# A change to a kernel

A Trainium2 kernel in raw Bass. Each change is traced through the code before it is run; then its result is given, and at the end why.

## The inputs

From the reference program:

~~~python
kernel_name = 'mk_prb_d2_jaxref_r8_a8e5d1'
~~~

The reference program's inputs, by name, type and shape:

~~~text
L0_attn_x: float32 [4, 256, 256]
L0_attn_w_qkv: float32 [256, 6144]
L0_attn_w_gates: float32 [256, 16]
L0_attn_w_out: float32 [2048, 256]
L0_ffn_router_weight: float32 [16, 256]
L0_ffn_e_bias: float32 [16]
L0_ffn_w_up: float32 [16, 256, 128]
L0_ffn_w_down: float32 [16, 128, 256]
L0_ffn_shared_up: float32 [256, 512]
L0_ffn_shared_down: float32 [512, 256]
L1_attn_Wq: float32 [2048, 256]
L1_attn_Wk: float32 [2048, 256]
L1_attn_Wv: float32 [2048, 256]
L1_attn_Wo: float32 [256, 2048]
L1_ffn_router_w: float32 [8, 256]
L1_ffn_gate_w: float32 [8, 704, 256]
L1_ffn_up_w: float32 [8, 704, 256]
L1_ffn_down_w: float32 [8, 256, 704]
~~~

## The kernel

This version passes the check below. Parts that the changes do not touch are left out, as marked.

~~~python
from contextlib import ExitStack
import concourse.bass as bass
from concourse import mybir
F32 = mybir.dt.float32
F32R = mybir.dt.float32r
ALU = mybir.AluOpType
ACT = mybir.ActivationFunctionType
X_AXIS = mybir.AxisListType.X
P = 128
D = 256
KC = D // P
SEQS = 4
TILES = 8
TOK = TILES * P
HALF = TOK // 2
HEADS = 16
PAIRS = HEADS // 2
E0, SHARED, E1 = 16, 4, 8
UNITS = E0 + SHARED
FULL, TAIL = 5, 64
CH = FULL + 1
# ... lines 22 to 26 left out
EPS = 1e-5
def bass_two_layers(nc, x_d, const_d, alibi_d, qk_d, v_d, o_d, router_d, up_d, down_d, gu_d, down1_d, out_d):
    with ExitStack() as ctx:
        def sb(name, shape, dt=F32):
            return ctx.enter_context(nc.sbuf_tensor(name, shape, dt))
        def sem(name):
            return ctx.enter_context(nc.semaphore(name))
        H1 = 2 * 2 * CH * HALF
        parts = sb("parts", [P, H1 + 2 * GU + 2 * CH * D], F32R)
        def region(at, *dims):
            n = 1
            for d in dims:
                n *= d
            names = " ".join(f"a{i}" for i in range(len(dims)))
            sizes = {f"a{i}": d for i, d in enumerate(dims)}
# ... lines 42 to 50 stand in the diff
        up_w = region(H1, 2, 2, KC, P)
        down_w = region(H1 + 1024, 2, 2, D)
        xn_t = sb("xn_t", [P, 2, KC, TOK], F32R)
# ... lines 54 to 60 stand in the diff
        pr_t = sb("pr_t", [P, SEQS, 3 * P])
        qk_raw = sb("qk_raw", [P, 2, KC * 2 * P])
        v_raw = sb("v_raw", [P, KC * 2 * P])
        o_raw = sb("o_raw", [P, 2 * D])
        alibi = sb("alibi", [P, 2, 3 * P])
        up_raw = sb("up_raw", [P, 2, KC * P])
        down_raw = sb("down_raw", [P, 2, D])
        gu_raw = sb("gu_raw", [P, GU])
        down1_raw = sb("down1_raw", [P, CH * D])
        router_raw = sb("router_raw", [P, KC, 32])
        const = sb("const", [P, 608])
        ident = const[:, 0:128]
        future = const[:, 480:608]
        e_bias = const[:, 128:144]
        tri16 = const[:, 144:400].rearrange("p (a b) -> p a b", a=16)
# ... lines 76 to 84 left out
        mean_var = sb("mean_var", [P, TILES, 2])
        var_eps = sb("var_eps", [P, TILES])
        std = sb("std", [P, TILES])
        rstd = sb("rstd", [P, TILES])
        newton = sb("newton", [P, TILES])
        logits = sb("logits", [P, TILES, 32])
        sig = sb("sig", [P, TILES, 32])
        coef = sb("coef", [P, TILES, UNITS])
        small = sb("small", [P, 8, 32])
        groups = sb("groups", [P, TILES, 4])
        choice = sb("choice", [P, TILES, 16])
        rank = sb("rank", [P, TILES, 16])
# ... lines 97 to 108 stand in the diff
        v_loaded, o_loaded = sem("v_loaded"), sem("o_loaded")
        up_loaded = [sem(f"up_loaded{s}") for s in range(2)]
        down_loaded = [sem(f"down_loaded{s}") for s in range(2)]
        gu_loaded, down1_loaded = sem("gu_loaded"), sem("down1_loaded")
        qk_w_hi, qk_w_split = sem("qk_w_hi"), sem("qk_w_split")
        v_w_hi, v_w_split = sem("v_w_hi"), sem("v_w_split")
        o_w_hi, o_w_split = sem("o_w_hi"), sem("o_w_split")
        up_w_hi, up_w_split = sem("up_w_hi"), sem("up_w_split")
        down_w_hi, down_w_split = sem("down_w_hi"), sem("down_w_split")
        gu_w_hi, gu_w_split = sem("gu_w_hi"), sem("gu_w_split")
        down1_w_hi, down1_w_split = sem("down1_w_hi"), sem("down1_w_split")
        router_hi, router_split = sem("router_hi"), sem("router_split")
        dve_chain = sem("dve_chain")
        var_ready, std_ready = sem("var_ready"), sem("std_ready")
        xn_ready, xn_turned, xn_hi, xn_split = sem("xn_ready"), sem("xn_turned"), sem("xn_hi"), sem("xn_split")
        logits_done, logits_copied, logits_exp = sem("logits_done"), sem("logits_copied"), sem("logits_exp")
        qk_done, qk_copied = sem("qk_done"), sem("qk_copied")
        v_done, v_copied = sem("v_done"), sem("v_copied")
        o_done, o_added = sem("o_done"), sem("o_added")
        scores_done, scores_read = sem("scores_done"), sem("scores_read")
# ... lines 129 to 131 left out
        turned, turned_copied = sem("turned"), sem("turned_copied")
        z_done, z_hi, z_split = sem("z_done"), sem("z_hi"), sem("z_split")
        up_done, relu_done, square_done, hid_hi, hid_split = (sem("up_done"), sem("relu_done"), sem("square_done"),
                                                              sem("hid_hi"), sem("hid_split"))
        down_done, y_added = sem("down_done"), sem("y_added")
        gu_done, silu_done, mul_done, hid1_hi, hid1_split = (sem("gu_done"), sem("silu_done"), sem("mul_done"),
                                                             sem("hid1_hi"), sem("hid1_split"))
# ... lines 139 to 154 stand in the diff
                    sp.dma_start(v_raw[:, :], v_d[L][p]).then_inc(v_loaded, 16)
                def load_o(p):
                    sp.dma_start(o_raw[:, :], o_d[L][p]).then_inc(o_loaded, 16)
                def load_alibi(h, s):
                    sp.dma_start(alibi[:, s, :], alibi_d[h]).then_inc(alibi_loaded[s], 16)
                if L == 1:
# ... lines 161 to 166 stand in the diff
                    sp.wait_ge(o_w_split, PAIRS)
                    load_alibi(0, 0)
                    load_alibi(1, 1)
                load_o(0)
                if L == 0:
                    for u in range(2):
                        sp.dma_start(up_raw[:, u, :], up_d[u]).then_inc(up_loaded[u], 16)
# ... lines 174 to 215 left out
        def _(pe):
            def product(out, w, x, first, last):
                nc.tensor.matmul(out, w[1], x[0], start=first, stop=False)
                nc.tensor.matmul(out, w[0], x[1], start=False, stop=False)
                return nc.tensor.matmul(out, w[0], x[0], start=False, stop=last)
            def xn_half(kc, half):
# ... lines 222 to 248 stand in the diff
                    if j == 0:
                        pe.wait_ge(qk_w_split, head + 1)
                    if j < 2 and before is not None:
                        pe.wait_ge(before[0], before[1] + j)
# ... lines 253 to 320 left out
            def pair_steps(L, p, first=False, last=False):
# ... lines 322 to 347 left out
                if not last:
                    project_qk(L, p + 1, 0, (qk_copied, 8 * pair + 7) if first else (o_added, 4 * pair - 1),
                               (2 * pair + 1, False))
# ... lines 351 to 356 stand in the diff
                    if not first:
                        pe.wait_ge(relu_done, 2 * u + (half - 3))
                    for kc in range(KC):
# ... lines 360 to 380 stand in the diff
                        pe.wait_ge(mul_done, 12 * e + (6 * half + c - 1))
                    n = 2 if c < FULL else 1
# ... lines 383 to 390 left out
            def down1(e, half, first):
# ... lines 392 to 394 left out
                for j in range(2):
                    if not first:
                        pe.wait_ge(y1_added, 4 * e + (2 * half + j - 3))
                    for i in range(2):
                        t = 2 * j + i
                        for c in range(CH):
                            h = tuple(h1_p[:, half, k, c, t * P:(t + 1) * P] for k in range(2))
                            w = tuple(down1_w[:, k, c, :] for k in range(2))
                            last = product(psum[:, down_bank[2 * half + j], i * D:(i + 1) * D], h, w,
# ... lines 404 to 428 stand in the diff
                        up(2 * i + 1, 1, False)
                        down(2 * i, 0, False)
# ... lines 431 to 443 stand in the diff
                    with pe.Fori(1, E1 - 1) as e:
                        gate_up(e, 1, False)
# ... lines 446 to 452 left out
        def _(act):
            def hi_part(dst, src):
                return nc.scalar.activation(dst, src, ACT.Copy)
            def split_router(L):
                W = 32 if L == 0 else E1
                act.wait_ge(router_loaded, 16 * (L + 1))
                if L == 1:
                    act.wait_ge(logits_done, 1)
                hi_part(router_w[:, 0, :, 0:W], router_raw[:, :, 0:W]).then_inc(router_hi, 1)
            def split_qk(L, p, s, old):
                head = 2 * p + (L * HEADS + s)
                act.wait_ge(qk_loaded[s], 16 * p + 16 * (L * PAIRS + 1))
                if old:
                    act.wait_ge(qk_done, 4 * head - 4)
                hi_part(qk_w[:, s, 0, :, :].rearrange("p a b -> p (a b)"), qk_raw[:, s, :]).then_inc(qk_w_hi, 1)
            def split_v(L, p, old):
                pair = p + L * PAIRS
                act.wait_ge(v_loaded, 16 * pair + 16)
                if old:
                    act.wait_ge(v_done, 4 * pair)
                hi_part(v_w[:, 0, :, :].rearrange("p a b -> p (a b)"), v_raw[:, :]).then_inc(v_w_hi, 1)
            def split_o(L, p, old):
                pair = p + L * PAIRS
                act.wait_ge(o_loaded, 16 * pair + 16)
                if old:
                    act.wait_ge(o_done, 4 * pair)
                hi_part(o_w[:, 0, :, :].rearrange("p a b -> p (a b)"), o_raw[:, :]).then_inc(o_w_hi, 1)
            def split_up(u, s, old):
                act.wait_ge(up_loaded[s], 8 * u + (16 - 8 * s))
                if old:
                    act.wait_ge(up_done, 2 * u - 2)
                hi_part(up_w[:, s, 0, :, :].rearrange("p a b -> p (a b)"), up_raw[:, s, :]).then_inc(up_w_hi, 1)
            def split_down(u, s, old):
                act.wait_ge(down_loaded[s], 8 * u + (16 - 8 * s))
                if old:
                    act.wait_ge(down_done, 4 * u - 4)
                hi_part(down_w[:, s, 0, :], down_raw[:, s, :]).then_inc(down_w_hi, 1)
# ... lines 490 to 525 left out
            def take_z(head, pair, s, old):
                for j in range(2):
                    act.wait_ge(z_done, 2 * head + (j + 1))
                    if old and s == 0 and j == 0:
                        act.wait_ge(o_done, 4 * pair)
                    hi_part(z_p[:, s, 0, j * HALF:(j + 1) * HALF], psum[:, z_bank[j], :]).then_inc(z_hi, 1)
            def copy_v(pair, j):
# ... lines 533 to 540 stand in the diff
                    nc.scalar.activation(qk[:, s, j % 2, (j // 2) * HALF:(j // 2 + 1) * HALF],
# ... lines 542 to 553 stand in the diff
                exponentials(L, 2 * pair, 2)
                copy_v(pair, 1)
# ... lines 556 to 572 stand in the diff
                    for b in range(SEQS):
                        copy_turned(2 * pair + 1, b)
            def hidden(u, s):
                for half in range(2):
                    act.wait_ge(up_done, 2 * u + (half + 1))
                    nc.scalar.activation(hid[:, half, :], psum[:, up_bank[2 * s + half], :],
                                         ACT.Relu).then_inc(relu_done, 1)
# ... lines 580 to 582 left out
                for half in range(2):
                    act.wait_ge(square_done, 2 * u + (half + 1))
                    hi_part(h0_p[:, s, 0, half * HALF:(half + 1) * HALF], hid[:, half, :]).then_inc(hid_hi, 1)
            def unit(u, s, up_old, down_old, more=True):
                if more:
                    split_up(u + 1, 1 - s, up_old)
# ... lines 589 to 595 stand in the diff
                    hi_part(h1_p[0:r, half, 0, c, :], hid[0:r, c % 2, :]).then_inc(hid1_hi, 1)
                for c in range(CH):
                    act.wait_ge(gu_done, 12 * e + (6 * half + c + 1))
                    if not (first and c < 2):
                        act.wait_ge(mul_done, 12 * e + (6 * half + c - 1))
                    r = P if c < FULL else TAIL
                    nc.scalar.activation(gate_act[0:r, c % 2, :], psum[0:r, up_bank[2 * (c % 2)], :],
# ... lines 603 to 624 stand in the diff
                else:
                    nc.scalar.activation(sig[:, :, 0:E1], logits[:, :, 0:E1], ACT.Exp).then_inc(logits_exp, 1)
                pair_steps(L, 0, first=True)
# ... lines 628 to 640 stand in the diff
                        unit(2 * i, 0, True, True)
                        unit(2 * i + 1, 1, True, True)
# ... lines 643 to 654 stand in the diff
                        for k in range(3):
                            split_down1(e + 1, k, True)
                    expert_half(E1 - 1, 1, False, False)
        @block.gpsimd
        def _(pool):
            def mask(head, b):
                pool.wait_ge(scores_read, 4 * head + (b + 1))
                blocks = sc[:, b, :].rearrange("p (c k) -> p c k", c=3)[:, 0:3:2, :]
                nc.gpsimd.tensor_tensor(blocks, blocks, future.unsqueeze(1).to_broadcast([P, 2, P]),
                                        ALU.add).then_inc(masked, 1)
            pool.wait_ge(const_loaded, 16)
# ... lines 666 to 676 stand in the diff
            def link(ins):
                links[0] += 1
                ins.then_inc(dve_chain, 1)
                dve.wait_ge(dve_chain, links[0])
            def lo_part(dst, src, hi):
                return nc.vector.tensor_tensor(dst, src, hi.bitcast(F32), ALU.subtract)
            def split_router(L):
                W = 32 if L == 0 else E1
                dve.wait_ge(router_hi, L + 1)
                lo_part(router_w[:, 1, :, 0:W], router_raw[:, :, 0:W], router_w[:, 0, :, 0:W]).then_inc(router_split, 1)
            def split_qk(L, p, s):
                head = 2 * p + (L * HEADS + s)
                dve.wait_ge(qk_w_hi, head + 1)
                lo_part(qk_w[:, s, 1, :, :].rearrange("p a b -> p (a b)"), qk_raw[:, s, :],
                        qk_w[:, s, 0, :, :].rearrange("p a b -> p (a b)")).then_inc(qk_w_split, 1)
            def split_v(L, p):
                dve.wait_ge(v_w_hi, p + (L * PAIRS + 1))
                lo_part(v_w[:, 1, :, :].rearrange("p a b -> p (a b)"), v_raw[:, :],
                        v_w[:, 0, :, :].rearrange("p a b -> p (a b)")).then_inc(v_w_split, 1)
            def split_o(L, p):
                dve.wait_ge(o_w_hi, p + (L * PAIRS + 1))
                lo_part(o_w[:, 1, :, :].rearrange("p a b -> p (a b)"), o_raw[:, :],
                        o_w[:, 0, :, :].rearrange("p a b -> p (a b)")).then_inc(o_w_split, 1)
            def split_up(u, s):
                dve.wait_ge(up_w_hi, u + 1)
                lo_part(up_w[:, s, 1, :, :].rearrange("p a b -> p (a b)"), up_raw[:, s, :],
                        up_w[:, s, 0, :, :].rearrange("p a b -> p (a b)")).then_inc(up_w_split, 1)
            def split_down(u, s):
                dve.wait_ge(down_w_hi, u + 1)
                lo_part(down_w[:, s, 1, :], down_raw[:, s, :], down_w[:, s, 0, :]).then_inc(down_w_split, 1)
            def split_gu(e, c):
                at, n = c * KC * 2 * P, KC * 2 * P if c < FULL else KC * P
                dve.wait_ge(gu_w_hi, CH * e + (c + 1))
                lo_part(gu_w[:, 1, at:at + n], gu_raw[:, at:at + n], gu_w[:, 0, at:at + n]).then_inc(gu_w_split, 1)
            def split_down1(e, k):
                dve.wait_ge(down1_w_hi, 3 * e + (k + 1))
# ... lines 713 to 738 stand in the diff
                b = tie[:, 0:tiles * n * n].rearrange("p (t i j) -> p t i j", t=tiles, i=n)
                other = values.unsqueeze(2).to_broadcast(shape)
# ... lines 741 to 746 left out
            def router_scores(L):
                W = 32 if L == 0 else E1
# ... lines 749 to 756 left out
                else:
# ... lines 758 to 761 left out
                    dve.wait_ge(logits_exp, 2)
                    link(nc.vector.tensor_reduce(per_tile[:, 0, :], sig[:, :, 0:E1], X_AXIS, ALU.add))
# ... lines 764 to 770 stand in the diff
                four = choice[:, :, :].rearrange("p t (g e) -> p (t g) e", e=4)
                a, b, c, d = (four[:, :, i] for i in range(4))
# ... lines 773 to 783 left out
                rank_of(groups[:, :, :], 4, TILES, beats, ties, tri4, rank[:, :, 0:4])
                link(nc.vector.tensor_scalar(groups[:, :, :], rank[:, :, 0:4], 2.0, None, ALU.is_lt))
# ... lines 786 to 793 stand in the diff
                link(nc.vector.tensor_scalar(per_tile[:, 0, :], per_tile[:, 0, :], 1e-20, None, ALU.add))
                link(nc.vector.reciprocal(per_tile[:, 1, :], per_tile[:, 0, :]))
                link(nc.vector.tensor_tensor(coef[:, :, 0:E0], rank[:, :, :],
                                             per_tile[:, 1, :].unsqueeze(2).to_broadcast([P, TILES, E0]), ALU.mult))
            def choose1():
                rank_of(sig[:, :, 0:E1], E1, TILES, beats1, ties1, tri8, rank[:, :, 0:E1])
                link(nc.vector.tensor_scalar(rank[:, :, 0:E1], rank[:, :, 0:E1], 2.0, None, ALU.is_lt))
                link(nc.vector.tensor_tensor(coef[:, :, 0:E1], rank[:, :, 0:E1], sig[:, :, 0:E1], ALU.mult))
# ... lines 802 to 826 left out
            def softmax(L, p, s, adding=None):
# ... lines 828 to 830 left out
                def add(j):
                    if adding is not None:
                        add_out(adding, j)
                if L == 1:
                    bias_and_max(head, 0, s)
                    bias_and_max(head, 1, s)
# ... lines 837 to 848 stand in the diff
                normalise(L, head, 3, gate_at)
                add(3)
            def take_z(head, s):
                for j in range(2):
                    dve.wait_ge(z_hi, 2 * head + (j + 1))
                    cols = slice(j * HALF, (j + 1) * HALF)
                    lo_part(z_p[:, s, 1, cols], psum[:, z_bank[j], :], z_p[:, s, 0, cols]).then_inc(z_split, 1)
            def add_out(pair, j):
                dve.wait_ge(o_done, 4 * pair + (j + 1))
                x2 = x_sb[:, 2 * j:2 * j + 2, :].rearrange("p a b -> p (a b)")
                nc.vector.tensor_tensor(x2, psum[:, proj_bank[j % 2], :], x2, ALU.add).then_inc(o_added, 1)
            def pair_steps(L, p, first=False, last=False):
                pair = p + L * PAIRS
                if L == 1:
# ... lines 863 to 907 stand in the diff
                    lo_part(h1_p[0:r, half, 1, c, :], hid[0:r, c % 2, :], h1_p[0:r, half, 0, c, :]).then_inc(hid1_split, 1)
                for c in range(CH):
# ... lines 910 to 915 left out
                    else:
                        r, up_part = TAIL, psum[TAIL:2 * TAIL, b, :]
                    nc.vector.tensor_tensor(hid[0:r, c % 2, :], gate_act[0:r, c % 2, :], up_part,
# ... lines 919 to 924 stand in the diff
            def add_expert(e, half):
                for j in range(2):
                    dve.wait_ge(down1_done, 4 * e + (2 * half + j + 1))
                    for i in range(2):
                        t = 4 * half + 2 * j + i
                        last = nc.vector.scalar_tensor_tensor(
# ... lines 931 to 988 stand in the diff
                        expert_half(e + 1, 0, False)
                        add_expert(e, 1)
# ... lines 991 to 1007 left out
        qk = np.concatenate([q, k], axis=3).reshape(HEADS, P, KC * 2 * P)
# ... lines 1009 to 1047 left out
    x_d = give("x", a(L0_attn_x).reshape(TILES, P, D).transpose(1, 0, 2))
# ... lines 1049 to 1052 left out
    router_d = [give("router0", router0), give("router1", router1)]
# ... lines 1054 to 1059 left out
~~~

## The check

Each version is built for the chip and then run in the instruction-level simulator with its race detector on. The run must end, and the outputs must be finite and agree with the reference within bounds. A version can fail by a data race, a semaphore race, a deadlock, NaN or inf, wrong values, a read of memory that it has not written, or a refusal by the build. The simulator fills memory that was never written with NaN and refuses most reads of bytes that still belong to an earlier tile.

## Change 1, to the kernel above

~~~diff
--- before.py
+++ after.py
@@ -42,9 +42,9 @@
             return parts[:, at:at + n].rearrange(f"p ({names}) -> p {names}", **sizes)
         qk_w = region(0, 2, 2, KC, 2 * P)
         v_w = region(2048, 2, KC, 2 * P)
-        o_w = region(3072, 2, 2, D)
-        z_p = region(4096, 2, 2, TOK)
-        h0_p = region(8192, 2, 2, TOK)
+        h0_p = region(3072, 2, 2, TOK)
+        z_p = region(7168, 2, 2, TOK)
+        o_w = region(11264, 2, 2, D)
         h1_p = region(0, 2, 2, CH, HALF)
         gu_w = region(H1, 2, GU)
         down1_w = region(H1 + 2 * GU, 2, CH, D)
@@ -54,7 +54,7 @@
         router_w = sb("router_w", [P, 2, KC, 32], F32R)
         x_sb = sb("x_sb", [P, TILES, D])
         qk = sb("qk", [P, 2, 2, TOK])
-        xn = qk[:, :, :, :].rearrange("p a b t -> p (a b t)")[:, 0:TILES * D].rearrange("p (t d) -> p t d", t=TILES)
+        xn = qk[:, 1, :, :].rearrange("p b t -> p (b t)").rearrange("p (t d) -> p t d", t=TILES)
         v_sb = sb("v_sb", [P, TILES, 2 * P])
         sc = sb("sc", [P, SEQS, 3 * P])
         pr = sb("pr", [P, SEQS, 3 * P])
@@ -97,12 +97,12 @@
         per_tile = sb("per_tile", [P, 2, TILES])
         beats = gu_raw[:, 0:1024]
         ties = gu_raw[:, 1024:2048]
-        beats1 = sc[:, :, :].rearrange("p b c -> p (b c)")[:, 0:512]
-        ties1 = sc[:, :, :].rearrange("p b c -> p (b c)")[:, 512:1024]
+        beats1 = up_raw[:, :, :].rearrange("p a b -> p (a b)")
+        ties1 = down_raw[:, :, :].rearrange("p a b -> p (a b)")
         psum = ctx.enter_context(nc.psum_tensor("psum", [P, 8, 512], F32))
         proj_bank, score_bank, prt_bank, z_bank = (0, 1), (2, 3), (4, 5), (6, 7)
         up_bank, down_bank = (0, 1, 2, 3), (4, 5, 6, 7)
-        x_loaded, const_loaded = sem("x_loaded"), sem("const_loaded")
+        x_loaded, const_loaded = [sem(f"x_loaded{i}") for i in range(2)], sem("const_loaded")
         router_loaded = sem("router_loaded")
         qk_loaded = [sem(f"qk_loaded{s}") for s in range(2)]
         alibi_loaded = [sem(f"alibi_loaded{s}") for s in range(2)]
@@ -139,16 +139,16 @@
         down1_done, y1_added = sem("down1_done"), sem("y1_added")
         pad_zero = sem("pad_zero")
         stored = sem("stored")
+        last_jobs = [(u, 2 * half + i) for half in range(2) for u in (UNITS - 2, UNITS - 1) for i in range(2)]
         block = ctx.enter_context(nc.Block())
         @block.sync
         def _(sp):
-            sp.dma_start(x_sb[:, :, :], x_d).then_inc(x_loaded, 16)
+            for half in range(2):
+                sp.dma_start(x_sb[:, 4 * half:4 * half + 4, :],
+                             x_d[:, 4 * half:4 * half + 4, :]).then_inc(x_loaded[half], 16)
             sp.dma_start(const[:, :], const_d).then_inc(const_loaded, 16)
             for L in range(2):
                 W = 32 if L == 0 else E1
-                if L == 1:
-                    sp.wait_ge(router_split, 1)
-                sp.dma_start(router_raw[:, :, 0:W], router_d[L]).then_inc(router_loaded, 16)
                 def load_qk(h, s):
                     sp.dma_start(qk_raw[:, s, :], qk_d[L][h]).then_inc(qk_loaded[s], 16)
                 def load_v(p):
@@ -161,6 +161,7 @@
                     sp.wait_ge(qk_w_split, HEADS)
                     sp.wait_ge(v_w_split, PAIRS)
                 load_qk(0, 0)
+                sp.dma_start(router_raw[:, :, 0:W], router_d[L]).then_inc(router_loaded, 16)
                 load_v(0)
                 load_qk(1, 1)
                 if L == 1:
@@ -222,27 +223,28 @@
                 return tuple(xn_t[:, i, kc, half * HALF:(half + 1) * HALF] for i in range(2))
             def xn_tile(kc, t):
                 return tuple(xn_t[:, i, kc, t * P:(t + 1) * P] for i in range(2))
-            def turn_xn(L):
-                if L == 0:
+            def turn_xn(L, half):
+                if L == 0 and half == 0:
                     pe.wait_ge(const_loaded, 16)
-                for half in range(2):
-                    pe.wait_ge(xn_ready, TILES * L + 4 * half + 4)
-                    for kc in range(KC):
-                        for t in range(4):
-                            last = nc.tensor.transpose(psum[:, 2 + 2 * half + kc, t * P:(t + 1) * P],
-                                                       xn[:, 4 * half + t, kc * P:(kc + 1) * P], ident)
-                        last.then_inc(xn_turned, 1)
-            def router(L):
+                pe.wait_ge(xn_ready, TILES * L + 4 * half + 4)
+                for kc in range(KC):
+                    for t in range(4):
+                        last = nc.tensor.transpose(psum[:, 2 + 2 * half + kc, t * P:(t + 1) * P],
+                                                   xn[:, 4 * half + t, kc * P:(kc + 1) * P], ident)
+                    last.then_inc(xn_turned, 1)
+            def router(L, half):
                 W = 32 if L == 0 else E1
-                pe.wait_ge(router_split, L + 1)
-                for t in range(TILES):
+                if half == 0:
+                    pe.wait_ge(router_split, L + 1)
+                for t in range(4 * half, 4 * half + 4):
                     for kc in range(KC):
                         last = product(psum[:, 6, t * W:(t + 1) * W], xn_tile(kc, t),
                                        (router_w[:, 0, kc, 0:W], router_w[:, 1, kc, 0:W]), kc == 0, kc == KC - 1)
-                last.then_inc(logits_done, 1)
-            def project_qk(L, p, s, before, turning=None):
+                if half == 1:
+                    last.then_inc(logits_done, 1)
+            def project_qk(L, p, s, before, turning=None, jobs=range(4)):
                 head = 2 * p + (L * HEADS + s)
-                for j in range(4):
+                for j in jobs:
                     half, c = j // 2, j % 2
                     if turning is not None:
                         turn_probs(*turning, j)
@@ -351,6 +353,9 @@
                 else:
                     for b in range(SEQS):
                         turn_probs(2 * pair + 1, False, b)
+            def attend_last(L):
+                for b in range(SEQS):
+                    attend(L * HEADS + HEADS - 1, L * PAIRS + PAIRS - 1, 1, b, False)
             def up(u, s, first):
                 pe.wait_ge(up_w_split, u + 1)
                 for half in range(2):
@@ -360,21 +365,22 @@
                         w = tuple(up_w[:, s, i, kc, :] for i in range(2))
                         last = product(psum[:, up_bank[2 * s + half], :], w, xn_half(kc, half), kc == 0, kc == KC - 1)
                     last.then_inc(up_done, 1)
+            def down_two(u, s, j, n, first):
+                pe.wait_ge(hid_split, 2 * u + (j // 2 + 1))
+                if not first:
+                    pe.wait_ge(y_added, n - 3)
+                for i in range(2):
+                    t = 2 * j + i
+                    h = tuple(h0_p[:, s, k, t * P:(t + 1) * P] for k in range(2))
+                    last = product(psum[:, down_bank[n % 4 if isinstance(n, int) else j], i * D:(i + 1) * D],
+                                   h, (down_w[:, s, 0, :], down_w[:, s, 1, :]), True, True)
+                last.then_inc(down_done, 1)
             def down(u, s, first):
                 pe.wait_ge(down_w_split, u + 1)
                 for j in range(4):
-                    if j % 2 == 0:
-                        pe.wait_ge(hid_split, 2 * u + (j // 2 + 1))
-                    if not first:
-                        pe.wait_ge(y_added, 4 * u + (j - 3))
-                    for i in range(2):
-                        t = 2 * j + i
-                        h = tuple(h0_p[:, s, k, t * P:(t + 1) * P] for k in range(2))
-                        last = product(psum[:, down_bank[j], i * D:(i + 1) * D], h,
-                                       (down_w[:, s, 0, :], down_w[:, s, 1, :]), True, True)
-                    last.then_inc(down_done, 1)
-            def gate_up(e, half, first):
-                for c in range(CH):
+                    down_two(u, s, j, 4 * u + j, first)
+            def gate_up(e, half, first, chunks=range(CH)):
+                for c in chunks:
                     if half == 0:
                         pe.wait_ge(gu_w_split, CH * e + (c + 1))
                     if not (first and c < 2):
@@ -404,25 +410,25 @@
                                            c == 0, c == CH - 1)
                     last.then_inc(down1_done, 1)
             for L in range(2):
-                turn_xn(L)
-                pe.wait_ge(xn_split, 4 * L + 4)
-                if L == 0:
-                    project_qk(L, 0, 0, None)
-                else:
-                    project_qk(L, 0, 0, (o_added, 4 * PAIRS - 1))
-                router(L)
+                before = None if L == 0 else (o_added, 4 * PAIRS - 1)
+                for half in range(2):
+                    turn_xn(L, half)
+                    pe.wait_ge(xn_split, 4 * L + 2 * half + 2)
+                    project_qk(L, 0, 0, before, jobs=(2 * half, 2 * half + 1))
+                    router(L, half)
                 pair_steps(L, 0, first=True)
                 with pe.Fori(1, PAIRS - 1) as p:
                     pair_steps(L, p)
                 pair_steps(L, PAIRS - 1, last=True)
-                for b in range(SEQS):
-                    attend(L * HEADS + HEADS - 1, L * PAIRS + PAIRS - 1, 1, b, False)
-                project_out(L, PAIRS - 1, (o_added, 4 * (L * PAIRS + PAIRS - 1) - 1))
-                if L == 0:
+                pe.wait_ge(o_added, 4 * (L * PAIRS + PAIRS - 1))
+                if L == 0:
+                    up(0, 0, True)
+                    attend_last(L)
+                    pe.wait_ge(scores_read, 4 * HEADS)
+                    up(1, 1, True)
+                    project_out(L, PAIRS - 1, (relu_done, 1))
+                    down(0, 0, True)
                     pe.wait_ge(o_added, 4 * PAIRS)
-                    up(0, 0, True)
-                    up(1, 1, True)
-                    down(0, 0, True)
                     up(2, 0, False)
                     down(1, 1, False)
                     with pe.Fori(1, UNITS // 2 - 1) as i:
@@ -431,13 +437,19 @@
                         up(2 * i + 2, 0, False)
                         down(2 * i + 1, 1, False)
                     up(UNITS - 1, 1, False)
-                    down(UNITS - 2, 0, False)
-                    down(UNITS - 1, 1, False)
+                    pe.wait_ge(down_w_split, UNITS)
+                    for n, (u, j) in enumerate(last_jobs):
+                        down_two(u, u % 2, j, 4 * (UNITS - 2) + n, False)
                 else:
+                    gate_up(0, 0, True, chunks=(0,))
+                    attend_last(L)
+                    pe.wait_ge(scores_read, 8 * HEADS)
+                    gate_up(0, 0, True, chunks=(1,))
+                    project_out(L, PAIRS - 1, (mul_done, 1))
                     pe.wait_ge(o_added, 8 * PAIRS)
-                    gate_up(0, 0, True)
-                    pe.wait_ge(pad_zero, 1)
+                    gate_up(0, 0, True, chunks=range(2, CH))
                     gate_up(0, 1, False)
+                    pe.wait_ge(pad_zero, 2)
                     down1(0, 0, True)
                     gate_up(1, 0, False)
                     down1(0, 1, True)
@@ -533,8 +545,8 @@
                 act.wait_ge(v_done, 4 * pair + (j + 1))
                 nc.scalar.activation(v_sb[:, 2 * j:2 * j + 2, :].rearrange("p a b -> p (a b)"),
                                      psum[:, proj_bank[j % 2], :], ACT.Copy).then_inc(v_copied, 1)
-            def copy_qk(head, s, turning=None):
-                for j in range(4):
+            def copy_qk(head, s, turning=None, jobs=range(4)):
+                for j in jobs:
                     if turning is not None:
                         copy_turned(turning, j)
                     act.wait_ge(qk_done, 4 * head + (j + 1))
@@ -542,12 +554,19 @@
                                          psum[:, proj_bank[j % 2], :], ACT.Copy).then_inc(qk_copied, 1)
             def pair_steps(L, p, first=False, last=False):
                 pair = p + L * PAIRS
+                def weights0():
+                    if not last:
+                        split_qk(L, p + 1, 0, True)
+                    if not first:
+                        split_o(L, p - 1, not (isinstance(p, int) and p == 1))
+                def weights1():
+                    if not last:
+                        split_qk(L, p + 1, 1, True)
+                        split_v(L, p + 1, True)
                 if L == 0:
                     softcap(2 * pair)
-                if not last:
-                    split_qk(L, p + 1, 0, True)
-                if not first:
-                    split_o(L, p - 1, not (isinstance(p, int) and p == 1))
+                if L == 1:
+                    weights0()
                 exponentials(L, 2 * pair, 0)
                 exponentials(L, 2 * pair, 1)
                 copy_v(pair, 0)
@@ -556,17 +575,31 @@
                 copy_v(pair, 2)
                 exponentials(L, 2 * pair, 3)
                 copy_v(pair, 3)
+                if L == 0:
+                    weights0()
+                if L == 1 and last:
+                    for c in range(3):
+                        split_gu(0, c, False)
                 if not first:
                     take_z(2 * pair - 1, pair - 1, 1, False)
                 copy_qk(2 * pair + 1, 1, turning=2 * pair)
                 if L == 0:
                     softcap(2 * pair + 1)
-                if not last:
-                    split_qk(L, p + 1, 1, True)
-                    split_v(L, p + 1, True)
+                if L == 1:
+                    weights1()
                 for b in range(SEQS):
                     exponentials(L, 2 * pair + 1, b)
+                if L == 0:
+                    weights1()
+                if L == 0 and last:
+                    split_up(0, 0, False)
+                    split_up(1, 1, False)
+                if L == 1 and last:
+                    for c in range(3, CH):
+                        split_gu(0, c, False)
                 take_z(2 * pair, pair, 0, not first)
+                if last:
+                    split_o(L, p, True)
                 if not last:
                     copy_qk(2 * pair + 2, 0, turning=2 * pair + 1)
                 else:
@@ -589,7 +622,7 @@
                 act.wait_ge(hid_split, 2 * u)
                 hidden(u, s)
                 split_down(u, s, down_old)
-            def expert_half(e, half, split_next, first):
+            def expert_half(e, half, split_next, first, after_first=None):
                 def take_hi(c):
                     act.wait_ge(mul_done, 12 * e + (6 * half + c + 1))
                     r = P if c < FULL else TAIL
@@ -603,22 +636,29 @@
                                          ACT.Silu).then_inc(silu_done, 1)
                     if c > 0:
                         take_hi(c - 1)
+                    elif after_first is not None:
+                        after_first()
                     if split_next:
                         split_gu(e + 1, c, True)
                 take_hi(CH - 1)
             for L in range(2):
-                split_router(L)
-                split_qk(L, 0, 0, False)
-                split_qk(L, 0, 1, False)
-                split_v(L, 0, False)
-                act.wait_ge(var_ready, L + 1)
-                nc.scalar.activation(std[:, :], var_eps[:, :], ACT.Sqrt).then_inc(std_ready, 1)
+                end = L * HEADS + HEADS - 1
                 for half in range(2):
+                    act.wait_ge(var_ready, 2 * L + half + 1)
+                    tiles = slice(4 * half, 4 * half + 4)
+                    nc.scalar.activation(std[:, tiles], var_eps[:, tiles], ACT.Sqrt).then_inc(std_ready, 1)
+                    if half == 0:
+                        split_qk(L, 0, 0, False)
+                    else:
+                        split_router(L)
+                        copy_qk(L * HEADS, 0, jobs=(0, 1))
                     for kc in range(KC):
                         act.wait_ge(xn_turned, 4 * L + 2 * half + kc + 1)
                         hi_part(xn_t[:, 0, kc, half * HALF:(half + 1) * HALF],
                                 psum[:, 2 + 2 * half + kc, :]).then_inc(xn_hi, 1)
-                copy_qk(L * HEADS, 0)
+                split_v(L, 0, False)
+                split_qk(L, 0, 1, False)
+                copy_qk(L * HEADS, 0, jobs=(2, 3))
                 act.wait_ge(logits_copied, L + 1)
                 if L == 0:
                     nc.scalar.activation(sig[:, :, :], logits[:, :, :], ACT.Exp, scale=-1.0).then_inc(logits_exp, 1)
@@ -628,13 +668,9 @@
                 with act.Fori(1, PAIRS - 1) as p:
                     pair_steps(L, p)
                 pair_steps(L, PAIRS - 1, last=True)
-                split_o(L, PAIRS - 1, True)
-                end = L * HEADS + HEADS - 1
-                if L == 0:
-                    split_up(0, 0, False)
-                    split_up(1, 1, False)
+                if L == 0:
+                    hidden(0, 0)
                     take_z(end, PAIRS - 1, 1, False)
-                    hidden(0, 0)
                     split_down(0, 0, False)
                     unit(1, 1, True, False)
                     with act.Fori(1, UNITS // 2 - 1) as i:
@@ -643,12 +679,9 @@
                     unit(UNITS - 2, 0, True, True)
                     unit(UNITS - 1, 1, True, True, more=False)
                 else:
-                    take_z(end, 2 * PAIRS - 1, 1, False)
-                    for c in range(CH):
-                        split_gu(0, c, False)
+                    expert_half(0, 0, False, True, after_first=lambda: take_z(end, 2 * PAIRS - 1, 1, False))
                     for k in range(3):
                         split_down1(0, k, False)
-                    expert_half(0, 0, False, True)
                     with act.Fori(0, E1 - 1) as e:
                         expert_half(e, 1, True, False)
                         expert_half(e + 1, 0, False, False)
@@ -666,11 +699,9 @@
             with pool.Fori(0, HEADS) as head:
                 for b in range(SEQS):
                     mask(head, b)
-            pool.wait_ge(up_done, 2 * UNITS)
-            pool.wait_ge(o_done, 8 * PAIRS)
-            for half in range(2):
-                last = nc.gpsimd.memset(h1_p[TAIL:P, half, :, FULL, :].bitcast(F32), 0.0)
-            last.then_inc(pad_zero, 1)
+            for half, left in enumerate((v_done, o_done)):
+                pool.wait_ge(left, 8 * PAIRS)
+                nc.gpsimd.memset(h1_p[TAIL:P, half, :, FULL, :].bitcast(F32), 0.0).then_inc(pad_zero, 1)
         @block.vector
         def _(dve):
             links = [0]
@@ -713,26 +744,39 @@
                 lo_part(down1_w[:, 1, 2 * k:2 * k + 2, :].rearrange("p a b -> p (a b)"),
                         down1_raw[:, 2 * k * D:(2 * k + 2) * D],
                         down1_w[:, 0, 2 * k:2 * k + 2, :].rearrange("p a b -> p (a b)")).then_inc(down1_w_split, 1)
-            def layernorm(L):
-                for t in range(TILES):
+            def variances(L, half):
+                tiles = range(4 * half, 4 * half + 4)
+                if L == 0:
+                    dve.wait_ge(x_loaded[half], 16)
+                for t in tiles:
                     if L == 1 and t % 2 == 0:
-                        dve.wait_ge(y_added, 4 * (UNITS - 1) + t // 2 + 1)
+                        dve.wait_ge(y_added, 4 * (UNITS - 2) + last_jobs.index((UNITS - 1, t // 2)) + 1)
                     last = nc.vector.bn_stats(stats[:, t, :], x_sb[:, t, :])
                 link(last)
-                for t in range(TILES):
+                for t in tiles:
                     last = nc.vector.bn_aggr(mean_var[:, t, :], stats[:, t, :])
                 link(last)
-                link(nc.vector.tensor_scalar(var_eps[:, :], mean_var[:, :, 1], EPS, None, ALU.add))
-                nc.vector.tensor_scalar(newton[:, :], var_eps[:, :], 1.0, None, ALU.mult).then_inc(var_ready, 1)
-                dve.wait_ge(std_ready, L + 1)
-                link(nc.vector.reciprocal(rstd[:, :], std[:, :]))
-                link(nc.vector.tensor_tensor(newton[:, :], rstd[:, :], rstd[:, :], ALU.mult))
-                link(nc.vector.tensor_tensor(newton[:, :], newton[:, :], var_eps[:, :], ALU.mult))
-                link(nc.vector.tensor_scalar(newton[:, :], newton[:, :], -0.5, 1.5, ALU.mult, ALU.add))
-                link(nc.vector.tensor_tensor(rstd[:, :], rstd[:, :], newton[:, :], ALU.mult))
-                for t in range(TILES):
+                four = slice(4 * half, 4 * half + 4)
+                nc.vector.tensor_scalar(var_eps[:, four], mean_var[:, four, 1], EPS, None,
+                                        ALU.add).then_inc(var_ready, 1)
+            def normalise_x(L, half):
+                four = slice(4 * half, 4 * half + 4)
+                r, v, n = rstd[:, four], var_eps[:, four], newton[:, four]
+                dve.wait_ge(std_ready, 2 * L + half + 1)
+                link(nc.vector.reciprocal(r, std[:, four]))
+                link(nc.vector.tensor_tensor(n, r, r, ALU.mult))
+                link(nc.vector.tensor_tensor(n, n, v, ALU.mult))
+                link(nc.vector.tensor_scalar(n, n, -0.5, 1.5, ALU.mult, ALU.add))
+                link(nc.vector.tensor_tensor(r, r, n, ALU.mult))
+                for t in range(4 * half, 4 * half + 4):
                     nc.vector.tensor_scalar(xn[:, t, :], x_sb[:, t, :], mean_var[:, t, 0:1], rstd[:, t:t + 1],
                                             ALU.subtract, ALU.mult).then_inc(xn_ready, 1)
+            def split_xn(L, half):
+                for kc in range(KC):
+                    dve.wait_ge(xn_hi, 4 * L + 2 * half + kc + 1)
+                    cols = slice(half * HALF, (half + 1) * HALF)
+                    lo_part(xn_t[:, 1, kc, cols], psum[:, 2 + 2 * half + kc, :],
+                            xn_t[:, 0, kc, cols]).then_inc(xn_split, 1)
             def rank_of(values, n, tiles, ahead, tie, tri, out):
                 shape = [P, tiles, n, n]
                 a = ahead[:, 0:tiles * n * n].rearrange("p (t i j) -> p t i j", t=tiles, i=n)
@@ -764,7 +808,7 @@
                     link(nc.vector.reciprocal(per_tile[:, 1, :], per_tile[:, 0, :]))
                     link(nc.vector.tensor_tensor(sig[:, :, 0:E1], sig[:, :, 0:E1],
                                                  per_tile[:, 1, :].unsqueeze(2).to_broadcast([P, TILES, E1]), ALU.mult))
-            def choose0():
+            def choose0_groups():
                 prob = sig[:, :, 0:E0]
                 link(nc.vector.tensor_tensor(choice[:, :, :], prob,
                                              e_bias.unsqueeze(1).to_broadcast([P, TILES, E0]), ALU.add))
@@ -786,8 +830,10 @@
                 by_group = choice[:, :, :].rearrange("p t (g e) -> p t g e", e=4)
                 link(nc.vector.tensor_tensor(by_group, by_group,
                                              groups[:, :, :].unsqueeze(3).to_broadcast([P, TILES, 4, 4]), ALU.mult))
-                for t in range(0, TILES, 4):
-                    rank_of(choice[:, t:t + 4, :], E0, 4, beats, ties, tri16, rank[:, t:t + 4, :])
+            def choose0_rank(t):
+                rank_of(choice[:, t:t + 4, :], E0, 4, beats, ties, tri16, rank[:, t:t + 4, :])
+            def choose0_weights():
+                prob = sig[:, :, 0:E0]
                 link(nc.vector.tensor_scalar(rank[:, :, :], rank[:, :, :], 2.0, None, ALU.is_lt))
                 link(nc.vector.tensor_tensor(rank[:, :, :], rank[:, :, :], prob, ALU.mult))
                 link(nc.vector.tensor_reduce(per_tile[:, 0, :], rank[:, :, :], X_AXIS, ALU.add))
@@ -837,12 +883,10 @@
                 normalise(L, head, 0, gate_at)
                 if L == 1:
                     bias_and_max(head, 2, s)
-                    add(0)
+                add(0)
                 normalise(L, head, 1, gate_at)
                 if L == 1:
                     bias_and_max(head, 3, s)
-                else:
-                    add(0)
                 add(1)
                 normalise(L, head, 2, gate_at)
                 add(2)
@@ -863,45 +907,73 @@
                     clip_scores(2 * pair)
                     dve.wait_ge(alibi_loaded[0], 16 * p + 16)
                     dve.wait_ge(scores_read, 8 * pair + 4)
-                if not last:
+                    if not last:
+                        split_qk(L, p + 1, 0)
+                softmax(L, p, 0)
+                if L == 0 and not last:
                     split_qk(L, p + 1, 0)
-                softmax(L, p, 0)
                 if not first:
                     split_o(L, p - 1)
+                if L == 0 and first:
+                    choose0_groups()
+                if L == 0 and last:
+                    choose0_rank(4)
+                if L == 1 and last:
+                    for c in range(3):
+                        split_gu(0, c)
+                if not first:
                     take_z(2 * pair - 1, 1)
                 if L == 1:
                     clip_scores(2 * pair + 1)
                     dve.wait_ge(alibi_loaded[1], 16 * p + 16)
                     dve.wait_ge(scores_read, 8 * pair + 8)
-                if not last:
-                    split_qk(L, p + 1, 1)
+                    if not last:
+                        split_qk(L, p + 1, 1)
                 softmax(L, p, 1, adding=None if first else pair - 1)
                 if not last:
+                    if L == 0:
+                        split_qk(L, p + 1, 1)
                     split_v(L, p + 1)
+                if L == 0 and first:
+                    choose0_rank(0)
+                if L == 1 and first:
+                    choose1()
+                if L == 0 and last:
+                    split_up(0, 0)
+                    split_up(1, 1)
+                if L == 1 and last:
+                    for c in range(3, CH):
+                        split_gu(0, c)
                 take_z(2 * pair, 0)
+                if last:
+                    split_o(L, p)
+                if L == 0 and last:
+                    choose0_weights()
             def hidden_lo(u, s):
                 for half in range(2):
                     dve.wait_ge(hid_hi, 2 * u + (half + 1))
                     cols = slice(half * HALF, (half + 1) * HALF)
                     lo_part(h0_p[:, s, 1, cols], hid[:, half, :], h0_p[:, s, 0, cols]).then_inc(hid_split, 1)
+            def add_two(u, j, n):
+                dve.wait_ge(down_done, n + 1)
+                if not (isinstance(n, int) and n < 4):
+                    dve.wait_ge(y_added, n - 3)
+                for i in range(2):
+                    t = 2 * j + i
+                    last = nc.vector.scalar_tensor_tensor(
+                        out=x_sb[:, t, :], in0=psum[:, down_bank[n % 4 if isinstance(n, int) else j], i * D:(i + 1) * D],
+                        scalar=coef[:, t, bass.ds(u, 1)], in1=x_sb[:, t, :], op0=ALU.mult, op1=ALU.add)
+                last.then_inc(y_added, 1)
             def add_unit(u):
                 for j in range(4):
-                    dve.wait_ge(down_done, 4 * u + (j + 1))
-                    if not (isinstance(u, int) and u == 0):
-                        dve.wait_ge(y_added, 4 * u + (j - 3))
-                    for i in range(2):
-                        t = 2 * j + i
-                        last = nc.vector.scalar_tensor_tensor(
-                            out=x_sb[:, t, :], in0=psum[:, down_bank[j], i * D:(i + 1) * D],
-                            scalar=coef[:, t, bass.ds(u, 1)], in1=x_sb[:, t, :], op0=ALU.mult, op1=ALU.add)
-                    last.then_inc(y_added, 1)
+                    add_two(u, j, 4 * u + j)
             def unit(u, s, more=True):
                 if more:
                     split_up(u + 1, 1 - s)
                 hidden_lo(u, s)
                 split_down(u, s)
                 add_unit(u - 1)
-            def expert_half(e, half, split_next, first=False):
+            def expert_half(e, half, split_next, first=False, after=(None, None)):
                 def take_lo(c):
                     dve.wait_ge(hid1_hi, 12 * e + (6 * half + c + 1))
                     r = P if c < FULL else TAIL
@@ -919,6 +991,8 @@
                                             ALU.mult).then_inc(mul_done, 1)
                     if c > 0:
                         take_lo(c - 1)
+                    if c < 2 and after[c] is not None:
+                        after[c]()
                     if split_next:
                         split_gu(e + 1, c)
                 take_lo(CH - 1)
@@ -931,58 +1005,47 @@
                             out=x_sb[:, t, :], in0=psum[:, down_bank[2 * half + j], i * D:(i + 1) * D],
                             scalar=coef[:, t, bass.ds(e, 1)], in1=x_sb[:, t, :], op0=ALU.mult, op1=ALU.add)
                     last.then_inc(y1_added, 1)
-            dve.wait_ge(x_loaded, 16)
             for L in range(2):
-                if L == 0:
-                    split_router(L)
-                    split_qk(L, 0, 0)
-                    split_qk(L, 0, 1)
-                    split_v(L, 0)
-                layernorm(L)
+                variances(L, 0)
+                normalise_x(L, 0)
                 if L == 1:
-                    split_router(L)
-                    split_qk(L, 0, 0)
-                    split_qk(L, 0, 1)
-                    split_v(L, 0)
-                for half in range(2):
-                    for kc in range(KC):
-                        dve.wait_ge(xn_hi, 4 * L + 2 * half + kc + 1)
-                        cols = slice(half * HALF, (half + 1) * HALF)
-                        lo_part(xn_t[:, 1, kc, cols], psum[:, 2 + 2 * half + kc, :],
-                                xn_t[:, 0, kc, cols]).then_inc(xn_split, 1)
+                    for n in range(4, 8):
+                        add_two(*last_jobs[n], 4 * (UNITS - 2) + n)
+                variances(L, 1)
+                split_qk(L, 0, 0)
+                split_xn(L, 0)
+                normalise_x(L, 1)
+                split_router(L)
+                split_xn(L, 1)
+                split_v(L, 0)
+                split_qk(L, 0, 1)
                 router_scores(L)
                 pair_steps(L, 0, first=True)
                 with dve.Fori(1, PAIRS - 1) as p:
                     pair_steps(L, p)
                 pair_steps(L, PAIRS - 1, last=True)
-                split_o(L, PAIRS - 1)
                 end = L * HEADS + HEADS - 1
-                if L == 0:
-                    split_up(0, 0)
-                    split_up(1, 1)
+                def add_last_out():
+                    for j in range(4):
+                        add_out(L * PAIRS + PAIRS - 1, j)
+                if L == 0:
+                    hidden_lo(0, 0)
                     take_z(end, 1)
-                    choose0()
-                    for j in range(4):
-                        add_out(PAIRS - 1, j)
-                    hidden_lo(0, 0)
                     split_down(0, 0)
+                    add_last_out()
                     unit(1, 1)
                     with dve.Fori(1, UNITS // 2 - 1) as i:
                         unit(2 * i, 0)
                         unit(2 * i + 1, 1)
                     unit(UNITS - 2, 0)
-                    unit(UNITS - 1, 1, more=False)
-                    add_unit(UNITS - 1)
+                    hidden_lo(UNITS - 1, 1)
+                    split_down(UNITS - 1, 1)
+                    for n in range(4):
+                        add_two(*last_jobs[n], 4 * (UNITS - 2) + n)
                 else:
-                    take_z(end, 1)
-                    for c in range(CH):
-                        split_gu(0, c)
-                    choose1()
-                    for j in range(4):
-                        add_out(2 * PAIRS - 1, j)
+                    expert_half(0, 0, False, first=True, after=(lambda: take_z(end, 1), add_last_out))
                     for k in range(3):
                         split_down1(0, k)
-                    expert_half(0, 0, False, first=True)
                     with dve.Fori(0, E1 - 1) as e:
                         expert_half(e, 1, True)
                         add_expert(e, 0)
~~~

### Trace

1. The diff in order.
 - `h0_p` moves to 3072, `z_p` to 7168, `o_w` to 11264. `xn` becomes `qk[:, 1]`. `beats1`/`ties1` move to `up_raw`/`down_raw`.
 - `x_loaded` becomes two semaphores. `last_jobs` is new. SP loads x in halves, and the router after `load_qk(0, 0)`.
 - PE: `turn_xn`, `router` and `project_qk` go by halves; `attend_last` and `down_two` are new; `up` or `gate_up` starts before the last `project_out` (banks 0-3).
 - ACT: weight splits move inside `pair_steps`; the square root goes by halves; `take_z` of the last head sits behind `hidden(0, 0)` or the first expert chunk.
 - Pool: two memsets, each with a wait and a `pad_zero` increment.
 - DVE: layernorm is split, `choose0`/`choose1` move into pairs, `add(0)` comes earlier, `add_two` is new, and the last adds follow `last_jobs`.

2. Layout of `parts`. `H1` = 2*2*6*512 = 12288. `qk_w` 0-2047, `v_w` 2048-3071, `h0_p` 3072-7167, `z_p` 7168-11263, `o_w` 11264-12287: disjoint. `h1_p` half 0 is 0-6143, over `qk_w`, `v_w` and part of `h0_p`; half 1 is 6144-12287, over the rest of `h0_p`, `z_p` and `o_w`. Early expert writes to half 0 follow `gu_done`, which PE posts after the last Q, K and V projections. Half 1 is gated up after `project_out(L, PAIRS - 1, (mul_done, 1))`, so `z_p` and `o_w` are no longer needed.

3. Does a pool memset hit live bytes? Half 0 clears 2560-3071 and 5632-6143 after `v_done` 64, which is 16 pairs times 4, so V is finished and `h0_p` is idle in layer 1. Half 1 clears 8704-9215 and 11776-12287 after `o_done` 64. PE waits `pad_zero` 2 before `down1`. Closed.

4. `xn` takes 2*1024 = 2048 columns, equal to `TILES * D`. The early `copy_qk(L * HEADS, 0, jobs=(0, 1))` writes `qk[:, 0]`, so it does not touch `xn`. `beats1` needs 8*8*8 = 512 columns; `up_raw` and `down_raw` have 512 each, and their last splits (unit 19) precede layer 1's first pair on DVE. The router load in layer 1 follows `sp.wait_ge(qk_w_split, HEADS)`, which lies after the layer 0 router split. These agree.

5. Can the start of a layer deadlock? Layer 0: DVE posts `var_ready` 1, ACT `std_ready` 1, DVE `xn_ready` 4, PE `xn_turned` 2, ACT `xn_hi` 2. DVE posts `var_ready` 2, takes `qk_w_hi` 1 and posts `xn_split` 2. PE projects jobs 0 and 1; ACT has done its second square root and the router and copies them. DVE normalises half 1 (`std_ready` 2), splits the router, and PE turns half 1. ACT then takes `xn_turned` 3 and 4. No cycle appears.

6. The tail of layer 0 attention. PE waits `o_added` 28, so banks 0 and 1 are free for `up(0, 0, True)`. `up(1, 1, True)` takes banks 2 and 3 after `scores_read` 64. `project_out` jobs 0 and 1 wait `relu_done` 1 and 2, when the two halves have been read. ACT runs `hidden(0, 0)`, `take_z`, `split_down`; DVE runs `hidden_lo`, `take_z`, `split_down`, `add_last_out`: the same order. `down(0, 0, True)` follows the Z read-out. The inner waits of `attend` and `project_out` are left out.

7. The steady units. `down_two(u, s, j, 4 * u + j, first)` keeps bank j and the wait for `4u + j - 3`. In the DVE loop `add_two(u, j, 4 * u + j)` waits `y_added` n-3, meaning add n-4 is complete. With the regular order, add n-4 is the previous unit's update of the same two tiles. These waits thus order both the bank reuse (PE's) and the read-after-write on `x_sb` (DVE's).

8. Does n-3 still name the right producer under `last_jobs`? The list is (18,0), (18,1), (19,0), (19,1), (18,2), (18,3), (19,2), (19,3), with n = 72 to 79. At n = 72, tiles 0 and 1 were last written by unit 17, n = 68, and the wait is 69: correct. At n = 74, job (19,0) reads and writes `x_sb[:, 0:2]`, last written by n = 72. The wait is `dve.wait_ge(y_added, n - 3)` = 71, which proves adds up to n = 70 only. It would take 73 to cover n = 72.

9. Does the other wait close it? `dve.wait_ge(down_done, n + 1)` at n = 74 waits 75. PE's job 74 waited `pe.wait_ge(y_added, n - 3)` = 71 as well, plus `hid_split` and `down_w_split`, whose DVE increments precede add 72. PE may therefore finish job 74 before add 72 ends, so 75 carries nothing about it. Between adds 72 and 74 on DVE stand only the two instructions of add 73 and its waits (`y_added` 70, `down_done` 74); PE job 73 waited only for 70. No path orders 72 before 74.

10. Does queue order on VectorE suffice? The Trainium skill's VectorE page says the DRAIN does not make a same-engine read-after-write safe without a semaphore, although one intervening op removed the staleness it measured. That is a hardware timing observation, not an ordering edge. This kernel puts `link` between dependent DVE ops, and formerly waited for `4 * u + (j - 3)` even four adds apart. The same hole repeats: n = 75 waits 72 but needs 74; n = 78 waits 75 but needs 77; n = 79 waits 76 but needs 78.

11. The remainder. In layer 1, `variances` waits 72 + 2 + 1 = 75 and 76 for tiles 0-3, then 79 and 80: right for the completed sums. Adds 76 to 79 run before `variances(1, 1)`; PE waits at most 76 and has no cycle with them. Router bank 6 is written after `xn_split` 6, which lies behind those adds on DVE. In the last pair, `choose0_rank(4)` uses `gu_raw` earlier than before. `coef` is complete before add 0. Whether `hid` shares bytes with something live cannot be told: its lines are left out.

12. Weighing. Start-up, relocated buffers and early banks close on printed waits. The reordered last adds keep a wait whose distance of four fits the old order, while the real dependency distance of unit 19's adds is two. This missing edge exists on every schedule. Simulated values may well be right, but the race detector should report the `x_sb` access between adds 72 and 74 first. The forecast is a data race.

Verdict before the run: it fails with a data race (chance of passing: 7 in 100).

### Result

The version failed with a data race.

~~~text
RaceCondition: Single-core race (core 0)
READ(x_sb) without proper synchronization with prior op WRITE(x_sb) which is DVE instruction #434, but this READ is only synchronized with DVE instructions through #433.
Prior Instruction I-5215 : DVE TensorTensor wait:S[o_done]>=31 out=[dt.float32@x_sb_set+1024:[[2048, 128], [1, 512]]] in=[dt.float32@psum_set:[[4096, 128], [1, 512]], dt.float32@x_sb_set+1024:[[2048, 128], [1, 512]]] op=AluOpType.add  update:S[o_added]++1
Current Instruction I-5233 : DVE TensorScalarPtr wait:S[down_done]>=3 out=[dt.float32@x_sb_set+1024:[[2048, 128], [1, 256]]] in=[dt.float32@psum_set+3072:[[4096, 128], [1, 256]], dt.float32@coef_set+80:[[160, 128], [1, 1]], dt.float32@x_sb_set+1024:[[2048, 128], [1, 256]]] op0=AluOpType.mult reverse0=False op1=AluOpType.add reverse1=False apply_transpose=False is_tensor_scalar_addr=False is_scalar_tensor_tensor=True is_tensor_tensor_scan=False negate_second_output=False 
~~~

## Trying a fix

The READ is `add_two(0, 2, 2)`, waiting `down_done` 3; the WRITE is `add_out(7, 2)`, waiting `o_done` 31, on `x_sb` from tile 4. For n < 4 `add_two` waits for nothing on DVE. Before the change PE waited `o_added` 32 ahead of `up(0, 0, True)`, so `down_done` carried the residual adds. The change put `down(0, 0, True)` ahead of that wait; the last two adds (`o_added` 31 and 32) are then uncovered. DVE must wait 32 itself after `add_last_out()`; moving PE's wait back before `down` would undo the early unit. The layer 1 tail keeps `o_added` 64 before `down1`. Trace steps 8 to 10 name a different hole of the same kind: unit 19's adds at n = 74, 75, 78, 79 follow their producers by two, so they need `y_added` n-1.

~~~diff
--- before.py
+++ after.py
@@ -958,5 +958,5 @@
                 dve.wait_ge(down_done, n + 1)
                 if not (isinstance(n, int) and n < 4):
-                    dve.wait_ge(y_added, n - 3)
+                    dve.wait_ge(y_added, n - 1 if isinstance(u, int) and u == UNITS - 1 else n - 3)
                 for i in range(2):
                     t = 2 * j + i
@@ -1034,4 +1034,5 @@
                     split_down(0, 0)
                     add_last_out()
+                    dve.wait_ge(o_added, 4 * PAIRS)
                     unit(1, 1)
                     with dve.Fori(1, UNITS // 2 - 1) as i:
~~~

After the 32nd `o_added` increment every residual add has completed, so unit 0 reads finished tiles. For unit 19 the waits become 73, 74, 77 and 78, exactly the adds of unit 18 to the same tiles. Both waits count increments that DVE has already issued, so neither can deadlock or take space. The remaining risk is a later fault that this one hid, in layer 1 or at a left-out line such as the `gu_raw` load; the printed waits there appear to close. Chance of passing: 78 in 100.

The patched version passed the check.

The run confirms both waits together; neither hunk ran alone, so the n-1 hunk is unproven, and the version was not run on a chip. The second hunk cures the race but holds all of `unit(1, 1)` for 32, where add 0 needs 29. The message shows that `o_added` 31 lacks cover at `down_done` 3, although the waits inside `project_out` are left out. Job 3 of `down(0, 0, True)` adds only the wait for `hid_split` 2, which DVE posts before `add_last_out()`, so 32 lacks cover too. "would undo the early unit" is false: PE's wait just before `down(0, 0, True)` leaves both early `up` calls.

## Why change 1 failed

The deciding rule comes from the message: DVE queue order is not synchronisation. Before the change, PE's wait for every output add made each `down_done` carry them. The VectorE page also denies that DRAIN protects a same-engine read-after-write, but one intervening op removed the measured staleness. Nine DVE ops stand between this pair, so harm on a chip is unlikely; not run.

The trace in hindsight. The outcome was reached through another pair than the reported one. Step 8 decided it: at n = 74 the wait is 71 while add 72 needs 73. That hole is real in the code, though no run shows it, and the patched version waits `n - 1` = 73 there.

Step 12 is false: "should report the `x_sb` access between adds 72 and 74 first". The report is `add_out(7, 2)` against `add_two(0, 2, 2)`. Step 6 listed `add_last_out` but never asked what the moved wait for `o_added` 32 had protected; step 7 tested only adds with the n-3 wait.

The result settles step 10's doubt: queue order with intervening DVE ops does not satisfy the checker. Step 6 left the inner waits of `project_out` open, and they remain unprinted, so step 12's "early banks close on printed waits" claims more than the printed code shows.

To carry over. When a PE wait is moved past a product whose semaphore DVE waits for, check whether that wait also ordered DVE's own earlier writes of the same accumulator. When accumulation jobs are reordered, recompute the wait that guards the accumulator from the last job on the same tiles, and the wait that guards a PSUM bank from the last job in that bank.
